# A change to a kernel

A Trainium2 kernel in raw Bass. Each change is traced through the code before it is run; then its result is given, and at the end why.

## The inputs

From the reference program:

~~~python
kernel_name = 'mk_gps_d2_gnn_r16_e8e491'
~~~

The reference program's inputs, by name, type and shape:

~~~text
x: float32 [625, 512]
src: int32 [10000]
dst: int32 [10000]
edge_type_2: int32 [10000]
L0_gnn_basis1: float32 [30, 512, 512]
L0_gnn_att1: float32 [2, 30]
L0_gnn_gate_w1: float32 [2, 512, 1]
L0_gnn_root1: float32 [512, 512]
L0_gnn_bias1: float32 [512]
L0_gnn_basis2: float32 [30, 512, 512]
L0_gnn_att2: float32 [2, 30]
L0_gnn_gate_w2: float32 [2, 512, 1]
L0_gnn_root2: float32 [512, 512]
L0_gnn_bias2: float32 [512]
L0_mix_kqv_w: float32 [512, 1536]
L0_mix_kqv_b: float32 [1536]
L0_mix_proj_w: float32 [512, 512]
L0_mix_proj_b: float32 [512]
L0_mix_n1_g: float32 [512]
L0_mix_n1_b: float32 [512]
L0_mix_n2_g: float32 [512]
L0_mix_n2_b: float32 [512]
L0_mix_mlp_w1: float32 [512, 512]
L0_mix_mlp_b1: float32 [512]
L0_mix_mlp_w2: float32 [512, 512]
L0_mix_mlp_b2: float32 [512]
L0_mix_w: float32 [256, 512]
L0_ffn_router_w: float32 [64, 512]
L0_ffn_w1: float32 [128, 512]
L0_ffn_b1: float32 [128]
L0_ffn_w2: float32 [512, 128]
L0_ffn_b2: float32 [512]
L1_gnn_norm1_g: float32 [512]
L1_gnn_norm1_b: float32 [512]
L1_gnn_norm2_g: float32 [512]
L1_gnn_norm2_b: float32 [512]
L1_gnn_W_conv: float32 [512, 512]
L1_gnn_b_conv: float32 [512]
L1_gnn_Wq: float32 [512, 512]
L1_gnn_Wk: float32 [512, 512]
L1_gnn_Wv: float32 [512, 512]
L1_gnn_Wo: float32 [512, 512]
L1_gnn_proj: float32 [256, 64]
L1_mix_w_qkv: float32 [1536, 512]
L1_mix_w_proj: float32 [512, 512]
L1_mix_b_proj: float32 [512]
L1_ffn_Wg: float32 [512, 8]
L1_ffn_bg: float32 [8]
L1_ffn_W1: float32 [8, 512, 2048]
L1_ffn_b1: float32 [8, 2048]
L1_ffn_W2: float32 [8, 2048, 512]
L1_ffn_b2: float32 [8, 512]
~~~

## The kernel

This version passes the check below. Parts that the changes do not touch are left out, as marked.

~~~python
import concourse.bass as bass
from concourse import mybir
from contextlib import ExitStack
N = 625
H = 512
NE = 10000
P = 125
TT = N // P
KT = H // 128
ET = NE // P
EU = 4
EG = ET // EU
# ... lines 13 to 17 left out
E1, F1 = 8, 2048
HEADS, DH = 8, 64
NA = 128
HALF = ((0, 312), (312, 313))
Y0 = 8
ROW = TT * H
COLW = 626
# ... lines 25 to 34 left out
PSUM_ORDER = [("rng", 1), ("A0", 8), ("hTa", 4), ("A2", 4), ("hTb", 1), ("xnTa", 3), ("A3", 4), ("xnTb", 2), ("A", 4),
              ("kq", 16), ("v", 5), ("wk", 3), ("xdk", 1), ("wq", 3),
              ("ks", 1), ("kptvA", 1), ("xdq", 1), ("kptvB", 1), ("qpT", 5), ("D", 1), ("pv", 2), ("proj", 5),
              ("h2Ta", 2), ("gate1", 1), ("h2Tb", 3), ("m1", 8),
              ("m2", 5), ("Z1", 16), ("h1T", 8), ("gate2", 1), ("h1r", 5), ("Z2b", 3), ("o2", 5),
              ("xfT", 5), ("rt", 1), ("hf", 2), ("pos", 1), ("fy", 5),
# ... lines 41 to 47 stand in the diff
def sum_order(layer):
    order = [(b, r) for b in range(NB - LAST * layer) for r in range(2)]
    return order + [(b, r) for r in range(2) for b in range(NB - LAST * layer, NB)]
SUM_AT = {(layer, b, r): 2 * NB * layer + i + 1 for layer in range(2) for i, (b, r) in enumerate(sum_order(layer))}
USE_OF = {}
for _n, (_layer, _b, _place) in enumerate(BASES):
    USE_OF[_layer, _b] = sum(at == _place for _, _, at in BASES[:_n]) + 1
A_BLOCK = [("A0", 0), ("A0", 4), ("A2", 0), ("A3", 0), ("A", 0)]
ROW_PARTS = ((0, 112), (112, 13))
TURNS = {"o2": (0, 1, 2, 4, 6), "xfT": (3, 5, 7, 8, 9)}
# ... lines 58 to 63 stand in the diff
for _n, _c in PSUM_ORDER:
    TILE0[_n] = _at
    _at += _c
ACT_READS = [("A0", 8), ("hTa", 4), ("A2", 4), ("hTb", 1), ("xnTa", 3), ("A3", 4), ("xnTb", 2), ("A", 4), ("kq", 16), ("v", 5), ("xdk", 1), ("wk", 5), ("ks", 1), ("kptvA", 1), ("xdq", 1), ("wq", 5),
             ("kptvB", 1), ("qpT", 5), ("pv", 2), ("h2Ta", 2), ("gate1", 1), ("h2Tb", 3), ("m1", 8), ("m2", 5),
             ("Z1", 16), ("h1T", 8), ("gate2", 1), ("h1r", 5), ("Z2", 16), ("xfT", 5), ("hf", 2),
             ("xn2a", 2), ("aq", 1), ("xn2b", 3), ("ak", 1), ("av", 1), ("ad", 1), ("uk", 8), ("xbw", 5), ("anT", 7), ("uq", 8), ("conv", 8), ("kv", 3),
             ("qfT", 4), ("xv", 5), ("atT", 1), ("ha", 1), ("xo", 8), ("xeT", 5), ("combT", 2)]
# ... lines 72 to 75 left out
def gps_two_layers(nc, I, out):
# ... lines 77 to 79 left out
    with ctx:
# ... lines 81 to 83 left out
        def S(name):
            if name not in sems:
                sems[name] = ctx.enter_context(nc.semaphore(name))
            return sems[name]
# ... lines 88 to 113 left out
        el_i = sb("el_i", [1, 16], i32)
        b2_split, ones_r = sb("b2_split", [33, H], f32r), sb("ones_r", [33, P], f32r)
        with ExitStack() as before:
# ... lines 117 to 121 left out
            weights = sb_before("weights", [128, 20736])
# ... lines 123 to 126 left out
        xe_hi, xe_lo = half[3], half[4]
        hid_hi, hid_lo = (sb(name, [128, 4, COLW], f32r) for name in ("hid_hi", "hid_lo"))
        sb("_rest_of_AT", [128, 2 * TT * N - 8 * COLW])
        sb("_raw_chunks", [128, 4096])
        ew_hi, ew_lo = (sb(name, [128, 4, 2048], f32r) for name in ("ew_hi", "ew_lo"))
# ... lines 132 to 136 left out
        def wmat(at, k=KT, n=H):
            return weights[:, at:at + k * n].rearrange("p (k n) -> p k n", k=k)
        z2_hi, z2_lo = (half[2], half[3]), (half[5], half[6])
        w2_hi = [t.rearrange("p (k n) -> p k n", k=KT) for t in (ew_hi[:, 1, :], ew_hi[:, 0, :])]
        w2_lo = [ew_hi[:, 2 + r, :].rearrange("p (k n) -> p k n", k=KT) for r in range(2)]
# ... lines 142 to 148 left out
        def rowvec(name, parts=P):
            return slot[7][0:parts, ROWS[name] * H:(ROWS[name] + 1) * H]
        def colvec(name, k):
            return cols[:, COL_AT[name] + k:COL_AT[name] + k + 1]
        x, xn, xnT = row(0), row(1), col(2)
        wrel = [[wmat(4096 + 2048 * (2 * l + r)) for r in range(2)] for l in range(2)]
        kqv_w = wmat(12288, KT, 3 * H)
        proj_w, mlp_w1, mlp_w2 = wmat(12288), wmat(14336), wmat(16384)
        root = [wmat(12288), wmat(12288)]
        prm_w = wmat(18432, KT, M)
        ffn_rt, ffn_w1, ffn_w2 = wmat(19456, KT, E0), wmat(19712, KT, F0), weights[:, 20224:20736]
        Wq, Wk, Wv, Wo = wmat(2048), wmat(8192), wmat(4096), wmat(6144)
        W_conv = wmat(0)
        projT = weights[:, 18432:18432 + M]
        Wg = wmat(20480, KT, E1)
        oh = slot[6][0:P, 0:438 * (EU + 1)].bitcast(f16)
        oh2 = slot[5][0:P, 0:438 * EU].bitcast(f16)
        oh_src = [[ring[:, 876 * u:876 * u + N] for u in range(EU)] for ring in (oh, oh2)]
        oh_dst = [[ring[:, 876 * u + 626:876 * u + 876] for u in range(EU)] for ring in (oh, oh2)]
# ... lines 168 to 171 left out
        dstf, relf = small[0:P, 480:560], small[0:P, 560:640]
        pres, gez = (tmp[0:P, i, 0:TT * ET // 2].bitcast(f16).rearrange("p (j t) -> p j t", j=TT) for i in range(2))
        rank2, held2 = (tmp[0:1, i, 256:256 + 2 * TT * EG].rearrange("p (i j q) -> p i j q", i=2, j=TT) for i in range(2))
        rg = small[0:1, 640:960]
# ... lines 176 to 182 stand in the diff
        conv_hi, conv_lo = (ew_lo[:, b, :].rearrange("p (k n) -> p k n", k=KT) for b in (1, 2))
        Z_AT = (5, 6)
        GATED = ((3, 4), (3, 1))
        h1 = col(4)
        def lin(t, name):
            return t[:, LIN[name], :].rearrange("p (k n) -> p k n", k=KT)
        def wait_split(eng, it, c, part=1):
            if c == 1:
                eng.wait_ge(S("ew_split1"), it + 1)
            else:
                eng.wait_ge(S("ew_split"), 14 * it + (2 * max(c - 1, 0) + part + 1))
        def raw1(c):
# ... lines 195 to 204 stand in the diff
        combT = half[6][0:72, 2, :]
        eb2_split = half[6][0:72, 3, 0:H]
        aqT = slot[1][:, 0:512].rearrange("p (k t) -> p k t", k=KT)
        akT = slot[1][:, 512:1024].rearrange("p (k t) -> p k t", k=KT)
# ... lines 209 to 214 left out
        xbw, xk_row, xv_row, xq, res = row(6), row(6), row(3), col(4), col(5)
# ... lines 216 to 227 left out
        hid = col(5)
        comb = small[0:P, 128:128 + TT * E1].rearrange("p (j e) -> p j e", j=TT)
# ... lines 230 to 236 left out
        HEAD_ORDER = [0, 2, 1, 3, 4, 6, 5, 7]
        def ub(stage, h):
            at = HEAD_ORDER.index(h)
            return B(stage, at // 2)[:, M * (at % 2):M * (at % 2) + M]
# ... lines 241 to 246 left out
        def B(stage, n=0):
            return bank[(TILE0[stage] + n) % 8]
        freed = {}
        for name, count in PSUM_ORDER:
            for n in range(count):
# ... lines 252 to 257 stand in the diff
        for n in range(3):
            freed[TILE0["wk"] + n] = ("wk", min(2 * n + 2, TT))
            freed[TILE0["wq"] + n] = ("wq", min(2 * n + 2, TT))
        for n in range(8):
            freed[TILE0["xo"] + n] = ("xo_low", n + 1)
            freed[TILE0["xpr"] + XP_TILE[n]] = ("xp", n + 1)
        for j in range(TT):
            freed[TILE0["xpr"] + X3_TILE[j]] = ("x3r", j + 1)
# ... lines 266 to 272 stand in the diff
                name, value = freed[g - 8]
                if name in READ0:
                    pe.wait_ge(S("act_read"), READ0[name] + value)
                else:
                    pe.wait_ge(S(name if name.endswith("_low") else name + "_out"), value)
            return B(stage, n)
        block = ctx.enter_context(nc.Block())
        @block.sync
        def _(sp):
            def load(dst, src, name):
                sp.dma_start(dst, src).then_inc(S(name), 16)
            x_rows = I["x"].rearrange("(j p) n -> p j n", p=P)
            for a, n in ROW_PARTS:
                load(edges[a:a + n, :, :], I["edges"][a:a + n, :, :], "edges_in")
            for a, n in ROW_PARTS:
                load(x[a:a + n, :, :], x_rows[a:a + n, :, :], "x_in")
            sp.wait_ge(S("x_in"), 32)
            load(kqv_w, I["L0_mix_kqv_w"].rearrange("(k p) n -> p k n", p=128), "kqv_in")
            load(prm_w, I["prm_wT"].rearrange("(k p) n -> p k n", p=128), "prm_in")
            load(gate_w[:, :, :, :], I["gate_w"], "gate_in")
            load(att[:, :, :, :], I["att"].partition_broadcast(128), "att_in")
            for name in ROWS:
                load(rowvec(name, 128), I["row_" + name].partition_broadcast(128), "rows_in")
            for i, name in enumerate(BIAS_ROWS):
                load(slot[7][64 * i:64 * i + 64, 0:H], I["row_" + name].partition_broadcast(64), "bias4_in")
            bases = [I[f"L0_gnn_basis{layer + 1}"].rearrange("b (k p) n -> b p k n", p=128) for layer in range(2)]
            user = {}
            for layer, b, at in BASES:
                if at in user:
                    sp.wait_ge(S("w_sum"), SUM_AT[user[at][0], user[at][1], 1])
                elif at == 18432:
                    sp.wait_ge(S("psum_full"), filled("wq", 3))
                elif at == 14336:
                    sp.wait_ge(S("psum_full"), filled("m1", 8))
                elif at == 16384:
                    sp.wait_ge(S("psum_full"), filled("m2", 5))
                user[at] = (layer, b)
                load(wmat(at), bases[layer][b], basis_sem(at))
            sp.wait_ge(S("w_sum"), SUM_AT[user[18432][0], user[18432][1], 1])
            load(ffn_rt, I["router_wT"].rearrange("(k p) n -> p k n", p=128), "ffn_in")
            load(ffn_w1, I["ffn_w1T"].rearrange("(k p) n -> p k n", p=128), "ffn_in")
            load(ffn_w2, I["ffn_w2T"], "ffn_in")
            sp.wait_ge(S("w_sum"), 4 * NB)
            load(W_conv, I["L1_gnn_W_conv"].rearrange("(k p) n -> p k n", p=128), "Wconv_in")
            load(Wq, I["L1_gnn_Wq"].rearrange("(k p) n -> p k n", p=128), "Wqkvo_in")
            sp.wait_ge(S("psum_full"), filled("o2", 5))
            load(Wk, I["L1_gnn_Wk"].rearrange("(k p) n -> p k n", p=128), "Wqkvo_in")
            load(Wv, I["L1_gnn_Wv"].rearrange("(k p) n -> p k n", p=128), "Wqkvo_in")
            load(Wo, I["L1_gnn_Wo"].rearrange("(k p) n -> p k n", p=128), "Wqkvo_in")
            load(projT[0:64, :], I["projT"], "projT_in")
            load(projT[64:128, :], I["projT"], "projT_in")
            load(small[0:P, 0:E1], I["L1_ffn_bg"].partition_broadcast(P), "Wg_in")
            load(eb1[:, :], I["eb1"], "eb_in")
            sp.wait_ge(S("psum_full"), filled("fy", 5))
            load(Wg, I["L1_ffn_Wg"].rearrange("(k p) n -> p k n", p=128), "Wg_in")
            sp.wait_ge(S("psum_full"), filled("ak", 1))
            sp.wait_ge(S("conv_split"), 1)
            w_lin = [I["w_projT"] if name == "proj" else I["w_qkvT"][:, H * QKV[name]:H * QKV[name] + H] for name in LIN_ORDER]
            for i in range(4):
                if i >= 2:
                    sp.wait_ge(S("lin_split"), i - 1)
# ... lines 334 to 352 stand in the diff
                e = sp.value_load(el_i[0:1, bass.ds(it + 1, 1)], min_val=0, max_val=E1 - 1)
                for c in range(8):
                    wait_split(sp, it + 1 if c >= 2 else it, (c + 6) % 8)
                    load_chunk(e, c)
            for j in range(TT):
                sp.wait_ge(S("x4"), TT * n_act + (j + 1))
                for a, n in ROW_PARTS:
                    sp.dma_start(out[P * j + a:P * j + a + n, :], x[a:a + n, j, :]).then_inc(S("stored"), 16)
            sp.wait_ge(S("stored"), 32 * TT)
        @block.gpsimd
        def _(pool):
# ... lines 364 to 427 left out
            pool.tensor_tensor(conv_lo, W_conv, conv_hi.bitcast(f32), ALU.subtract).then_inc(S("conv_split"), 1)
# ... lines 429 to 432 left out
            def split_linear(i, used):
                hi, lo = (t[:, LIN[LIN_ORDER[i]], :] for t in (ew_hi, ew_lo))
                raw = weights[:, 2048 * (i % 2):2048 * (i % 2) + 2048]
# ... lines 436 to 438 left out
                pool.tensor_tensor(lo, raw, hi.bitcast(f32), ALU.subtract).then_inc(S("lin_split"), 1)
            pool.wait_ge(S("kmax"), 1)
            pool.partition_all_reduce(amax_kr, amax_k, 128, bass.bass_isa.ReduceOp.max).then_inc(S("kmax_all"), 1)
# ... lines 442 to 447 left out
            link(pool.memset(xe_hi[:, :, N:COLW].bitcast(f32), 0.0))
            pool.memset(xe_lo[:, :, N:COLW].bitcast(f32), 0.0).then_inc(S("pads"), 1)
            pool.memset(eb2_split.bitcast(f32), 0.0).then_inc(S("pads"), 1)
            pool.wait_ge(S("eb2_high"), 2)
            pool.tensor_tensor(eb2_split[64:64 + E1, :], eb2, eb2_split[0:E1, :].bitcast(f32), ALU.subtract).then_inc(S("eb2_low"), 1)
# ... lines 453 to 455 left out
            for j in range(TT):
                pool.wait_ge(S("xe_col"), j + 1)
                pool.wait_ge(S("act_read"), READ0["xeT"] + j + 1)
                pool.tensor_tensor(xe_lo[:, :, P * j:P * j + P], col(2)[:, :, P * j:P * j + P],
# ... lines 460 to 472 stand in the diff
                act.dma_start(dst, src).then_inc(S(name), 16)
            step = [0]
            def link(ins):
                step[0] += 1
                ins.then_inc(S("act_step"), 1)
                act.wait_ge(S("act_step"), step[0])
            def sqrt_for(n, e):
                act.wait_ge(S("ln_var"), n + 1)
                act.activation(sd[:, :] if e == 2 else sd[0:P, :], mv[0:P, :, 1:2].rearrange("p j o -> p (j o)"), ACT.Sqrt,
                               bias=eps[0:P, e:e + 1]).then_inc(S("ln_std"), 1)
            def sqrt_of_tile(name, e, j):
                act.wait_ge(S(name + "_var"), j + 1)
                act.activation(sd[0:P, j:j + 1], mv[0:P, j, 1:2], ACT.Sqrt, bias=eps[0:P, e:e + 1]).then_inc(S(name + "_std"), 1)
# ... lines 486 to 488 left out
            def copy_out(stage, n, dst, src, func=ACT.Copy, **kw):
                act.wait_ge(S("psum_full"), filled(stage, n + 1))
                act.activation(dst, src, func, **kw).then_inc(S("act_read"), 1)
            load(cols[:, :], I["cols"], "cols_in")
            act.wait_ge(S("consts"), 1)
            act.wait_ge(S("x_in"), 32)
            for j in range(TT):
                ins = act.activation(xn[:, j, :], x[:, j, :], ACT.Copy, accum_out=x_sum[:, j:j + 1])
            link(ins)
            link(act.activation(x_mean, x_sum, ACT.Copy, scale=-1.0 / H))
# ... lines 499 to 501 left out
            act.activation(sd[0:P, :], x_sum, ACT.Sqrt, bias=eps[0:P, 0:1], scale=1.0 / H).then_inc(S("x_std"), 1)
            act.wait_ge(S("h_var"), 1)
            act.activation(sd[0:P, :], hv, ACT.Sqrt, bias=eps[0:P, 1:2], scale=1.0 / H).then_inc(S("h_std"), 1)
            for j in range(TT):
                act.activation(xn[:, j, :], x[:, j, :], ACT.Identity, scale=rs[0:P, j:j + 1], bias=nmr[:, j:j + 1]).then_inc(S("xn_row"), 1)
            act.wait_ge(S("h_rs"), 1)
            for j in range(TT):
                act.wait_ge(S("xn_row"), j + 1)
                act.activation(row(3)[:, j, :], xn[:, j, :], ACT.Copy, scale=hv[:, j:j + 1]).then_inc(S("h_row"), 1)
# ... lines 511 to 544 left out
            act.activation(bias4[:, :], slot[7][:, 0:H], ACT.Copy).then_inc(S("bias4_high"), 1)
# ... lines 546 to 548 left out
            def exps(w, xd, dst, xdv):
                copy_out(xd, 0, xdv, B(xd)[0:P, 0:TT])
                act.wait_ge(S("act_read"), READ0[xd] + 1)
                for j in range(TT):
                    act.wait_ge(S("psum_full"), filled(w, j // 2 + 1))
                    act.activation(dst[:, j, :], B(w, j // 2)[0:P, M * (j % 2):M * (j % 2) + M], ACT.Exp,
                                   bias=xdv[:, j:j + 1]).then_inc(S("act_read"), 1)
# ... lines 556 to 594 left out
            for r in range(2):
                if r:
                    act.wait_ge(S("x_y"), 80)
                for j in range(TT):
                    act.activation(row(3 + r)[:, j, :], xn[:, j, :], ACT.Copy, scale=gates[:, 0, j, r:r + 1]).then_inc(S("xg1"), 1)
# ... lines 600 to 602 left out
            for l, Z in enumerate(("Z1", "Z2")):
                if l == 1:
# ... lines 605 to 611 left out
                    for j in range(TT):
                        act.wait_ge(S("psum_full"), filled("h1r", j + 1))
                        act.activation(row(GATED[1][0])[:, j, :], B("h1r", j)[0:P, :], ACT.Copy, scale=gates[:, 1, j, 0:1]).then_inc(S("xg2"), 1)
                        copy_out("h1r", j, row(GATED[1][1])[:, j, :], B("h1r", j)[0:P, :], ACT.Copy, scale=gates[:, 1, j, 1:2])
                for n in range(16):
# ... lines 617 to 619 left out
                    else:
                        Z2_filled(act, n)
                        act.activation(col(Z_AT[r])[:, m, a:a + w], Z2_bank(n)[:, 0:w], ACT.Copy).then_inc(S("act_read"), 1)
                    if l == 1 and n % 8 == 7:
                        act.wait_ge(S("act_read"), READ0["Z2"] + n + 1)
                        act.activation(z2_hi[r][:, :, 0:N], col(Z_AT[r])[:, :, 0:N], ACT.Copy).then_inc(S("o2_high"), 1)
                    if l == 1 and n in (11, 13):
                        act.wait_ge(S("w_sum"), SUM_AT[1, NB - 1, (n - 11) // 2])
                        act.activation(w2_hi[(n - 11) // 2], wrel[1][(n - 11) // 2], ACT.Copy).then_inc(S("o2_high"), 1)
# ... lines 629 to 655 left out
            act.activation(sd[:, 0:KT], mv[:, 0:KT, 1:2].rearrange("p j o -> p (j o)"), ACT.Sqrt, bias=eps[:, 0:1]).then_inc(S("bn_std"), 1)
            for k in range(KT):
                act.wait_ge(S("bn1"), k + 1)
                act.activation(xb_hi[:, k, 0:N], col(3)[:, k, 0:N], ACT.Copy).then_inc(S("xb_high"), 1)
# ... lines 660 to 662 left out
            for h in HEAD_ORDER:
                act.activation(ke[:, h, :], ub("uk", h), ACT.Exp, bias=abias_k[:, h:h + 1]).then_inc(S("act_read"), 1)
# ... lines 665 to 669 left out
            for h in HEAD_ORDER:
                act.activation(qe[:, h, :], ub("uq", h), ACT.Exp, bias=abias_q[:, h:h + 1]).then_inc(S("act_read"), 1)
# ... lines 672 to 690 left out
            for n in range(8):
                m, (a, w) = by_half(n)
                copy_out("xo", n, hid_hi[:, m, a:a + w], B("xo", n)[:, 0:w])
            act.wait_ge(S("bn_var"), 2)
            act.activation(sd[:, 0:KT], mv[:, 0:KT, 1:2].rearrange("p j o -> p (j o)"), ACT.Sqrt, bias=eps[:, 0:1]).then_inc(S("bn_std"), 1)
            act.wait_ge(S("eb_in"), 32)
            act.wait_ge(S("pads"), 2)
            act.activation(eb2_split[0:E1, :], eb2, ACT.Copy).then_inc(S("eb2_high"), 1)
            act.activation(eb2_split[32:32 + E1, :], eb2, ACT.Copy).then_inc(S("eb2_high"), 1)
            for j in range(TT + 1):
                if j < TT:
                    sqrt_of_tile("xe_row", 0, j)
                if j:
                    tile = B("xeT", j - 1)[:, 0:KT * P].rearrange("p (k t) -> p k t", k=KT)
                    act.wait_ge(S("psum_full"), filled("xeT", j))
                    act.activation(col(2)[:, :, P * j - P:P * j], tile, ACT.Copy).then_inc(S("xe_col"), 1)
                    copy_out("xeT", j - 1, xe_hi[:, :, P * j - P:P * j], tile)
# ... lines 708 to 726 stand in the diff
                act.wait_ge(S("eh_out"), 32 * it + 1)
# ... lines 728 to 740 stand in the diff
        def _(dve):
            step = [0]
            def link(ins):
                step[0] += 1
# ... lines 745 to 747 left out
            def layernorm(src, dst, name, wait=None):
                for j in range(TT):
                    if wait:
                        dve.wait_ge(S(wait), j + 1)
# ... lines 752 to 759 left out
                for j in range(TT):
                    dve.tensor_scalar(dst[:, j, :], src[:, j, :], mv[0:P, j, 0:1], rs[0:P, j:j + 1],
                                      ALU.subtract, ALU.mult).then_inc(S(name), 1)
# ... lines 763 to 813 left out
            dve.tensor_tensor(pres[:, 0:TT - 1, :], gez[:, 0:TT - 1, :], gez[:, 1:TT, :], ALU.subtract).then_inc(S("presence"), 1)
# ... lines 815 to 853 left out
            def sum_bases(layer, first, last):
                for b, r in sum_order(layer)[first:last]:
                    at = place[layer, b]
                    dve.wait_ge(S(basis_sem(at)), 16 * USE_OF[layer, b])
# ... lines 858 to 873 left out
            dve.tensor_tensor(b2_split[32:33, :], rowvec("ffn_b2", 128)[32:33, :], b2_split[32:33, :].bitcast(f32),
                              ALU.subtract).then_inc(S("b2_split"), 1)
# ... lines 876 to 888 left out
            def y_row(j):
                dve.wait_ge(S(f"proj_bias{j}"), 16)
                dve.wait_ge(S("psum_full"), filled("proj", j + 1))
                dve.scalar_tensor_tensor(row(4)[:, j, :], B("proj", j)[0:P, :], rD[:, j:j + 1], row(3)[:, j, :],
                                         ALU.mult, ALU.add).then_inc(S("proj_out"), 1)
# ... lines 894 to 899 left out
            for i, r in ((1, 0), (2, 0), (3, 1), (4, 1)):
                dve.wait_ge(S("o2_high"), i)
                if i in (1, 4):
                    dve.tensor_tensor(z2_lo[r][:, :, 0:N], col(Z_AT[r])[:, :, 0:N], z2_hi[r][:, :, 0:N].bitcast(f32),
                                      ALU.subtract).then_inc(S("o2_low"), 1)
                else:
                    dve.tensor_tensor(w2_lo[r], wrel[1][r], w2_hi[r].bitcast(f32), ALU.subtract).then_inc(S("o2_low"), 1)
# ... lines 907 to 941 left out
            dve.tensor_tensor(T[1], T[0], mx8[:, :, 0:1].to_broadcast([P, TT, E0]), ALU.subtract).then_inc(S("gap"), 1)
# ... lines 943 to 964 left out
            def lower_half(k):
                dve.wait_ge(S("xb_high"), k + 1)
                dve.tensor_tensor(xb_lo[:, k, 0:N], col(3)[:, k, 0:N], xb_hi[:, k, 0:N].bitcast(f32), ALU.subtract).then_inc(S("xb_low"), 1)
# ... lines 968 to 976 left out
            dve.scalar_tensor_tensor(abias_k, adiag[:, 8:16], -1.0, amax_kr, ALU.mult, ALU.subtract).then_inc(S("phi_bias"), 1)
# ... lines 978 to 984 left out
            dve.scalar_tensor_tensor(abias_q, adiag[:, 0:8], -1.0, amax_q, ALU.mult, ALU.subtract).then_inc(S("phi_bias"), 1)
# ... lines 986 to 991 left out
            dve.tensor_tensor(hid_lo[:, :, 0:N], col(2)[:, :, 0:N], hid_hi[:, :, 0:N].bitcast(f32), ALU.subtract).then_inc(S("xn2_split"), 1)
# ... lines 993 to 999 left out
            def phi_min(n):
                dve.wait_ge(S("psum_full"), filled("xk", n + 1) if n < TT else filled("xq", n - TT + 1))
# ... lines 1002 to 1019 left out
            for n in range(2):
                dve.wait_ge(S("psum_full"), filled("at", n + 1))
# ... lines 1022 to 1043 left out
            for n in range(8):
                m, (a, w) = by_half(n)
                dve.wait_ge(S("act_read"), READ0["xo"] + n + 1)
                dve.tensor_tensor(hid_lo[:, m, a:a + w], B("xo", n)[:, 0:w], hid_hi[:, m, a:a + w].bitcast(f32),
                                  ALU.subtract).then_inc(S("xo_low"), 1)
# ... lines 1049 to 1065 left out
            U = [table(6, i, E1) for i in range(6)]
            dve.wait_ge(S("psum_full"), filled("el", 1))
            dve.wait_ge(S("Wg_in"), 32)
            dve.tensor_tensor(U[0], B("el")[0:P, 0:TT * E1].rearrange("p (j e) -> p j e", j=TT),
                              small[0:P, 0:E1].unsqueeze(1).to_broadcast([P, TT, E1]), ALU.add).then_inc(S("el_out"), 1)
            dve.wait_ge(S("el_out"), 1)
            largest(U[0])
            link(dve.tensor_tensor(U[1], U[0], mx8[:, :, 1:2].to_broadcast([P, TT, E1]), ALU.is_ge))
            sel = U[5].rearrange("p j e -> p (j e)")[:, 0:E1]
            dve.tensor_reduce(sel, U[1].rearrange("p j e -> p e j"), AX.X, ALU.add).then_inc(S("selected"), 1)
            dve.tensor_tensor(eexp, top2, top1, ALU.subtract).then_inc(S("gap"), 1)
            for i, (name, first) in enumerate((("y_mm", Y0), ("eh_out", 1), ("hid_split", 1))):
                dve.memset(small[0:1, 1015 + i:1016 + i], 0.0).then_inc(S(name), first)
            dve.wait_ge(S("psum_full"), filled("en", 1))
            key1, srt = small[0:1, 808:816], small[0:1, 816:824]
            dve.scalar_tensor_tensor(key1, B("en")[0:1, 0:E1], 0.5, rev, ALU.is_ge, ALU.mult).then_inc(S("en_out"), 1)
# ... lines 1082 to 1084 left out
            link(dve.tensor_scalar(key1, key1, float(E1), None, ALU.add))
            dve.tensor_copy(el_i[0:1, 0:8], key1).then_inc(S("elist"), 1)
            dve.wait_ge(S("elist"), 1)
            link(dve.tensor_scalar(srt, srt, 0.5, None, ALU.is_ge))
# ... lines 1089 to 1094 stand in the diff
            link(dve.tensor_tensor(b2, s1, eexp, ALU.mult))
            dve.tensor_tensor(U[2], U[2], bc(s1, E1), ALU.mult)
            link(dve.tensor_tensor(U[3], U[3], bc(b2, E1), ALU.mult))
            link(dve.tensor_tensor(comb, U[2], U[3], ALU.add))
            dve.wait_ge(S("pads"), 3)
            high, low, again = (comb72[:, :, 32 * i:32 * i + E1] for i in range(3))
            dve.tensor_copy(again, comb)
            link(dve.tensor_copy(high, comb))
            dve.tensor_tensor(low, comb, high.bitcast(f32), ALU.subtract).then_inc(S("comb"), 1)
            for j in range(TT):
                dve.wait_ge(S("psum_full"), filled("eb2", j + 1))
# ... lines 1106 to 1122 stand in the diff
                        dve.wait_ge(S("y_last"), (TT - 1) * it + j + 1)
                    else:
# ... lines 1125 to 1130 stand in the diff
                for i, (a, b) in enumerate(pairs):
                    ins = pe.matmul(out, a, b, start=i == 0, stop=i == len(pairs) - 1)
                return ins
            def tile_to_cols(stage, n, j, src, ready):
# ... lines 1135 to 1139 left out
            def cols_out(stage, w, at, act_in, tiles=KT, n0=0, k_in=KT):
                for m in range(tiles):
                    for hf, (a, wd) in enumerate(HALF):
                        n = n0 + 2 * m + hf
                        bk = claim(pe, stage, n)
                        group(bk[:, 0:wd], [(w[:, k, at + 128 * m:at + 128 * m + 128], act_in[:, k, a:a + wd])
                                            for k in range(k_in)]).then_inc(S("psum_full"), 1)
            def rows_out(stage, act_in, w, at=0, k_in=KT, width=H):
                for j in range(TT):
                    bk = claim(pe, stage, j)
                    group(bk[0:P, 0:width], [(act_in[:, k, P * j:P * j + P], w[:, k, at:at + width])
                                             for k in range(k_in)]).then_inc(S("psum_full"), 1)
            def split_cols(out, wh, wl, th, tl, m, a):
                w = 314 if a else 312
                return group(out[:, 0:w], [(wt[:, k, 128 * m:128 * m + 128], t[:, k, a:a + w]) for k in range(KT)
                                           for wt, t in ((wh, th), (wh, tl), (wl, th))])
            def split_rows_out(stage, name):
                wh, wl = lin(ew_hi, name), lin(ew_lo, name)
                for j in range(TT):
                    bk = claim(pe, stage, j)
                    group(bk[0:P, :], [(t[:, k, P * j:P * j + P], wt[:, k, :]) for k in range(KT)
                                       for t, wt in ((hid_hi, wh), (hid_hi, wl), (hid_lo, wh))]).then_inc(S("psum_full"), 1)
# ... lines 1162 to 1171 left out
            group(bk[0:1, 0:TT * ET], [(ones16[0:P, 0:1], pres.rearrange("p j t -> p (j t)"))]).then_inc(S("psum_full"), 1)
            for j in range(TT):
                stage, n = A_BLOCK[j]
                parts = [(B(stage, n + q), q // 2, HALF[q % 2]) for q in range(4)]
# ... lines 1176 to 1257 left out
            for c in range(2):
                bk = claim(pe, "pv", c)
                group(bk[:, :], [(vtkp[:, k, 128 * c:128 * c + 128], proj_w[:, k, :]) for k in range(KT)]).then_inc(S("psum_full"), 1)
# ... lines 1261 to 1268 left out
            for n in range(8):
# ... lines 1270 to 1272 left out
                group(bk[:, 0:w], [(mlp_w1[:, k, 128 * m:128 * m + 128], col(5)[:, k, a:a + w]) for k in range(KT)]).then_inc(S("psum_full"), 1)
# ... lines 1274 to 1362 left out
            cols_out("hf", ffn_w1, 0, col(2), tiles=1)
# ... lines 1364 to 1368 left out
            pe.wait_ge(S("act_read"), READ0["hf"] + 2)
            pe.wait_ge(S("b2_split"), 1)
            for j in range(TT):
                bk = claim(pe, "fy", j)
                group(bk[0:P, :], [(ones_r[:, :], b2_split[:, :]), (hfT[:, P * j:P * j + P], ffn_w2)]).then_inc(S("psum_full"), 1)
# ... lines 1374 to 1392 left out
            group(bk[:, :], [(col(2)[:, k, 0:NA], Wv[:, k, :]) for k in range(KT)]).then_inc(S("psum_full"), 1)
# ... lines 1394 to 1433 left out
            for n in range(8):
                m, (a, w) = n // 2, HALF[n % 2]
                bk = claim(pe, "conv", n)
                group(bk[:, 0:w], [(xbw[:, i, 128 * m:128 * m + 128], An[:, i, a:a + w]) for i in range(TT)]).then_inc(S("psum_full"), 1)
# ... lines 1438 to 1475 left out
            for n in range(8):
                m, (a, w) = by_half(n)
                split_cols(claim(pe, "xq", n), lin(ew_hi, "q"), lin(ew_lo, "q"), hid_hi, hid_lo, m, a).then_inc(S("psum_full"), 1)
            pe.wait_ge(S("xkv_out"), 1)
            for n in range(8):
# ... lines 1481 to 1483 left out
                group(bk[:, 0:w], [(kvb[:, m, :], xq[:, m, a:a + w])]).then_inc(S("psum_full"), 1)
            pe.wait_ge(S("lin_split"), 4)
            def projected(n):
# ... lines 1487 to 1489 left out
                split_cols(bk, lin(ew_hi, "proj"), lin(ew_lo, "proj"), hid_hi, hid_lo, m, a).then_inc(S("psum_full"), 1)
# ... lines 1491 to 1502 left out
            def expert_logits(j):
                pe.wait_ge(S("xe_col"), j + 1)
                return group(B("el")[0:P, E1 * j:E1 * j + E1], [(col(2)[:, k, P * j:P * j + P], Wg[:, k, :]) for k in range(KT)])
            pe.wait_ge(S("Wg_in"), 32)
            for j in range(TT):
                tile_to_cols("xeT", j, j, row(1), "xe_row")
                if j == 1:
                    claim(pe, "el")
                if j:
                    expert_logits(j - 1)
            expert_logits(TT - 1).then_inc(S("psum_full"), 1)
# ... lines 1514 to 1562 stand in the diff
_PLAIN = ["x", "L0_gnn_basis1", "L0_gnn_basis2", "L0_gnn_root1", "L0_gnn_root2", "L0_mix_kqv_w",
          "L0_mix_proj_w", "L0_mix_mlp_w1", "L0_mix_mlp_w2", "L1_gnn_Wq", "L1_gnn_Wk", "L1_gnn_Wv", "L1_gnn_Wo", "L1_gnn_W_conv",
          "L1_ffn_Wg", "L1_ffn_bg", "L1_ffn_W1", "L1_ffn_W2", "L1_ffn_b2"]
def kernel(**inputs):
    import numpy as _np
# ... lines 1568 to 1572 left out
    by_feature = dict({n: g[src] for n, src in _COLS.items()}, kq_b=g["L0_mix_kqv_b"][:2 * H])
# ... lines 1574 to 1584 left out
    laid["eb1"] = g["L1_ffn_b1"].reshape(E1, F1 // 128, 128).transpose(2, 0, 1).reshape(128, E1 * F1 // 128)
    for name, src in (("v_b", g["L0_mix_kqv_b"][2 * H:]), ("proj_b", g["L0_mix_proj_b"]), ("mlp_b2", g["L0_mix_mlp_b2"]),
# ... lines 1587 to 1597 left out
~~~

## The check

Each version is built for the chip and then run in the instruction-level simulator with its race detector on. The run must end, and the outputs must be finite and agree with the reference within bounds. A version can fail by a data race, a semaphore race, a deadlock, NaN or inf, wrong values, a read of memory that it has not written, or a refusal by the build. The simulator fills memory that was never written with NaN and refuses most reads of bytes that still belong to an earlier tile. The race detector takes semaphore waits and drains, with what follows from them, as order. Queue order serves between TensorE's matmuls and transposes, except in the row-tile case below; on another engine it does not order a compute instruction's write after an earlier compute instruction's read, whatever the distance. It also counts as data races, when nothing orders them, two engines on one PSUM bank and 32-partition quadrant, reads included; two matmuls from different row tiles of one tiling mode into one bank and quadrant; and two Pool instructions in which different Q7 cores both read or both write the same 16 partitions, the cores being counted from each operand's start partition. A wait on an engine's compute instruction covers its earlier compute instructions. Most reads of SBUF or PSUM bytes last written under another tensor's name are refused, padding included.

## Change 1, to the kernel above

~~~diff
--- before.py
+++ after.py
@@ -41,7 +41,7 @@
               ("xn2a", 2), ("aq", 1), ("xn2b", 3), ("ak", 1), ("av", 1), ("uk", 4), ("ad", 1), ("xbw", 5), ("anT", 7), ("uq", 4), ("conv", 8), ("kv", 3),
               ("qfT", 4), ("xk", 5), ("at", 2), ("xv", 5), ("atT", 1), ("xkv", 1), ("ha", 1),
               ("xq", 8), ("xo", 8), ("xpr", 13),
-              ("xeT", 5), ("el", 1), ("en", 1), ("combT", 2), ("eb2", 5), ("eh", 3)]
+              ("xeT", 5), ("el", 1), ("en", 1), ("eh", 3), ("wait", 3), ("combT", 2), ("again", 3), ("eb2", 5)]
 BASES = [(0, b, (0, 2048, 8192, 10240)[b % 4]) for b in range(NB)]
 BASES += [(1, b, at) for b, at in enumerate([18432, 0, 2048, 14336] + [(16384, 18432, 0, 2048, 14336)[b % 5] for b in range(NB - 4)])]
 LAST = 4
@@ -58,6 +58,7 @@
 XP_TILE, X3_TILE = (0, 1, 2, 3, 4, 6, 8, 9), (5, 7, 10, 11, 12)
 def by_half(n):
     return n % 4, HALF[n // 4]
+UNCOUNTED = {"combT": 6, "eb2": 9}
 def basis_sem(at):
     return f"basis_in{at // 2048}"
 TILE0, _at = {}, 0
@@ -176,7 +177,7 @@
         AT0 = AT[:, 0, :, :].rearrange("p j s -> p (j s)")
         AT1 = AT[:, 1, :, :].rearrange("p j s -> p (j s)")
         An = AT[:, 1, :, :]
-        LIN = {"k": 0, "v": 2, "q": 3, "proj": 1}
+        LIN = {"k": 0, "v": 2, "q": 1, "proj": 3}
         LIN_ORDER = ["k", "v", "q", "proj"]
         QKV = {"q": 0, "k": 1, "v": 2}
         xb_hi, xb_lo = half[5], half[3]
@@ -195,10 +196,15 @@
             return wmat(2048 * (c % 2), KT, 256)
         def raw2(c):
             return wmat(2048 * (c % 2) + 1024, 2, H)
+        candidates = weights[:, 2048:2048 + 1024 * E1].rearrange("p (q f) -> p q f", f=128)
+        def chunk_block(c):
+            return (c + 3) % 4
+        def first_part(t, f):
+            return t[:, chunk_block(0), 0:1024].rearrange("p (k f) -> p k f", k=KT)[:, :, 128 * f:128 * f + 128]
         def w1_half(t, f):
-            return t[:, f // 2 % 4, 0:1024].rearrange("p (k f) -> p k f", k=KT)[:, :, 128 * (f % 2):128 * (f % 2) + 128]
+            return t[:, chunk_block(f // 2), 0:1024].rearrange("p (k f) -> p k f", k=KT)[:, :, 128 * (f % 2):128 * (f % 2) + 128]
         def w2_half(t, f):
-            return t[:, f // 2 % 4, 1024 + H * (f % 2):1024 + H * (f % 2) + H]
+            return t[:, chunk_block(f // 2), 1024 + H * (f % 2):1024 + H * (f % 2) + H]
         eb1 = sb("eb1", [128, E1 * F1 // 128])
         eb1_now = sb("eb1_now", [128, F1 // 128])
         eb2 = slot[7][0:E1, 520:1032]
@@ -252,6 +258,7 @@
                 freed[TILE0[name] + n] = (name, n + 1)
         for n in range(3):
             freed[TILE0["Z2b"] + n] = ("Z2", 16)
+            freed[TILE0["wait"] + n] = ("xeT", n + 3)
         for n in range(4):
             freed[TILE0["uk"] + n] = ("uk", 2 * n + 2)
             freed[TILE0["uq"] + n] = ("uq", 2 * n + 2)
@@ -266,7 +273,7 @@
         def filled(stage, count):
             if stage in TURNS:
                 return TILE0["o2"] + TURNS[stage][count - 1] + 1
-            return TILE0[stage] + count
+            return TILE0[stage] + count - UNCOUNTED.get(stage, 0)
         def claim(pe, stage, n=0):
             g = TILE0[stage] + n
             if g >= 8:
@@ -334,19 +341,26 @@
                 load(wmat(2048 * (i % 2)), w_lin[i].rearrange("(k p) n -> p k n", p=128), f"lin_in{i % 2}")
             sp.wait_ge(S("psum_full"), filled("ha", 1))
             load(eb2, I["L1_ffn_b2"], "eb_in")
-            sp.wait_ge(S("elist"), 1)
+            sp.wait_ge(S("psum_full"), filled("xq", 8))
             sp.wait_ge(S("lin_split"), 4)
             w1v = I["L1_ffn_W1"].rearrange("e (k p) f -> e p k f", p=128)
+            for e in range(E1):
+                for f in range(2):
+                    load(candidates[:, 8 * e + 4 * f:8 * e + 4 * f + 4, :], w1v[e, :, :, 128 * f:128 * f + 128], "cand_in")
+            sp.wait_ge(S("elist"), 1)
             w2v = I["L1_ffn_W2"].rearrange("e (f p) n -> e p f n", p=128)
-            def load_chunk(e, c):
+            def load_chunk(e, c, first=False):
                 w1c, w2c = raw1(c), raw2(c)
-                sp.dma_start(w1c, w1v[bass.ds(e, 1), :, :, 256 * c:256 * c + 256].rearrange("o p k f -> (o p) k f")).then_inc(S(f"ew_in{c % 2}"), 16)
+                if not first:
+                    sp.dma_start(w1c, w1v[bass.ds(e, 1), :, :, 256 * c:256 * c + 256].rearrange("o p k f -> (o p) k f")).then_inc(S(f"ew_in{c % 2}"), 16)
                 sp.dma_start(w2c, w2v[bass.ds(e, 1), :, 2 * c:2 * c + 2, :].rearrange("o p f n -> (o p) f n")).then_inc(S(f"ew2_in{c % 2}"), 16)
             e = sp.value_load(el_i[0:1, 0:1], min_val=0, max_val=E1 - 1)
             for c in range(8):
-                if c >= 2:
+                if c == 1:
+                    sp.wait_ge(S("first_low"), 2)
+                elif c:
                     wait_split(sp, 0, c - 2)
-                load_chunk(e, c)
+                load_chunk(e, c, first=c == 0)
             sp.wait_ge(S("elist"), 2)
             n_act = sp.value_load(el_i[0:1, 8:9], min_val=2, max_val=E1)
             with sp.Fori(0, n_act - 1) as it:
@@ -460,13 +474,21 @@
                                    xe_hi[:, :, P * j:P * j + P].bitcast(f32), ALU.subtract).then_inc(S("xe_low"), 1)
             pool.wait_ge(S("elist"), 2)
             n_act = pool.value_load(el_i[0:1, 8:9], min_val=2, max_val=E1)
-            with pool.Fori(0, n_act) as it:
+            def lower_halves(it, first=False):
                 for c in (0, 2, 3, 4, 5, 6, 7):
                     for part in range(2):
+                        if first and c == part == 0:
+                            continue
                         at = 1024 * part
                         pool.wait_ge(S("ew_high"), 16 * it + (2 * c + part + 1))
-                        pool.tensor_tensor(ew_lo[:, c % 4, at:at + 1024], weights[:, 2048 * (c % 2) + at:2048 * (c % 2) + at + 1024],
-                                           ew_hi[:, c % 4, at:at + 1024].bitcast(f32), ALU.subtract).then_inc(S("ew_split"), 1)
+                        if first and c == 0:
+                            pool.wait_ge(S("first_low"), 2)
+                        ins = pool.tensor_tensor(ew_lo[:, chunk_block(c), at:at + 1024], weights[:, 2048 * (c % 2) + at:2048 * (c % 2) + at + 1024],
+                                                 ew_hi[:, chunk_block(c), at:at + 1024].bitcast(f32), ALU.subtract)
+                        ins.then_inc(S("ew_split"), 2 if first and c == 0 else 1)
+            lower_halves(0, first=True)
+            with pool.Fori(0, n_act - 1) as it:
+                lower_halves(it + 1)
         @block.scalar
         def _(act):
             def load(dst, src, name):
@@ -708,19 +730,45 @@
             act.wait_ge(S("gap"), 2)
             act.activation(eexp, eexp, ACT.Exp).then_inc(S("gap_exp"), 1)
             link(act.activation(small[0:1, 1010:1011], eps[0:1, 0:1], ACT.Silu))
+            act.wait_ge(S("elist"), 1)
+            act.wait_ge(S("cand_in"), 16 * 2 * E1)
+            e = act.value_load(el_i[0:1, 0:1], min_val=0, max_val=E1 - 1)
+            for f in range(2):
+                act.activation(first_part(ew_hi, f), candidates[:, bass.ds(8 * e + 4 * f, 4), :], ACT.Copy).then_inc(S("first_high"), 1)
+            act.activation(eb1_now[:, :], eb1[:, bass.ds(16 * e, 16)], ACT.Copy).then_inc(S("eb1_now"), 1)
             for n in range(2):
                 w = (500, 125)[n]
                 copy_out("combT", n, combT[:, 500 * n:500 * n + w], B("combT", n)[0:72, 0:w])
             act.wait_ge(S("elist"), 2)
             n_act = act.value_load(el_i[0:1, 8:9], min_val=2, max_val=E1)
-            def split_chunk(it, c):
+            def split_chunk(it, c, parts=(0, 1)):
                 act.wait_ge(S("y_mm"), 16 * it + 2 * c - 6 + Y0)
-                for part, name in enumerate(("ew_in", "ew2_in")):
-                    act.wait_ge(S(f"{name}{c % 2}"), 64 * it + 16 * (c // 2) + 16)
+                for part in parts:
+                    held = 16 if part == 0 and c % 2 == 0 else 0
+                    act.wait_ge(S(("ew_in", "ew2_in")[part] + str(c % 2)), 64 * it + 16 * (c // 2) + 16 - held)
                     at = 2048 * (c % 2) + 1024 * part
-                    act.activation(ew_hi[:, c % 4, 1024 * part:1024 * part + 1024], weights[:, at:at + 1024], ACT.Copy)\
+                    act.activation(ew_hi[:, chunk_block(c), 1024 * part:1024 * part + 1024], weights[:, at:at + 1024], ACT.Copy)\
                         .then_inc(S("ew_high"), 1)
-            with act.Fori(0, n_act) as it:
+            def silu(it, f):
+                for hf in range(2):
+                    a, w = ((0, 312), (312, 314))[hf]
+                    n = 2 * f + hf
+                    act.wait_ge(S("hid_split"), 16 * it + max(f - 3, 0) + 1)
+                    act.wait_ge(S("eh_mm"), 32 * it + n + 1)
+                    act.activation(hid[:, f % 4, a:a + w], B("eh", n % 3)[:, 0:w], ACT.Silu,
+                                   bias=eb1_now[:, f:f + 1]).then_inc(S("eh_out"), 1)
+            act.wait_ge(S("eh_out"), 1)
+            act.wait_ge(S("eb1_now"), 1)
+            for f in range(16):
+                silu(0, f)
+                if f == 0:
+                    split_chunk(0, 0, parts=(1,))
+                elif f < 4:
+                    split_chunk(0, f)
+                elif f % 2 == 0 and f < 12:
+                    split_chunk(0, f // 2 + 2)
+            with act.Fori(0, n_act - 1) as rest:
+                it = rest + 1
                 e = act.value_load(el_i[0:1, bass.ds(it, 1)], min_val=0, max_val=E1 - 1)
                 split_chunk(it, 0)
                 split_chunk(it, 1)
@@ -728,13 +776,7 @@
                 act.activation(eb1_now[:, :], eb1[:, bass.ds(16 * e, 16)], ACT.Copy).then_inc(S("eb1_now"), 1)
                 act.wait_ge(S("eb1_now"), it + 1)
                 for f in range(16):
-                    for hf in range(2):
-                        a, w = ((0, 312), (312, 314))[hf]
-                        n = 2 * f + hf
-                        act.wait_ge(S("hid_split"), 16 * it + max(f - 3, 0) + 1)
-                        act.wait_ge(S("eh_mm"), 32 * it + n + 1)
-                        act.activation(hid[:, f % 4, a:a + w], B("eh", n % 3)[:, 0:w], ACT.Silu,
-                                       bias=eb1_now[:, f:f + 1]).then_inc(S("eh_out"), 1)
+                    silu(it, f)
                     if f % 2 == 0 and f < 12:
                         split_chunk(it, f // 2 + 2)
         @block.vector
@@ -1089,6 +1131,11 @@
             link(dve.tensor_reduce(key1[:, 0:1], srt, AX.X, ALU.add))
             dve.tensor_copy(el_i[0:1, 8:9], key1[:, 0:1]).then_inc(S("elist"), 1)
             one_hots(U[0], E1, U[2:4], idx)
+            e = dve.value_load(el_i[0:1, 0:1], min_val=0, max_val=E1 - 1)
+            for f in range(2):
+                dve.wait_ge(S("first_high"), f + 1)
+                dve.tensor_tensor(first_part(ew_lo, f), candidates[:, bass.ds(8 * e + 4 * f, 4), :], first_part(ew_hi, f).bitcast(f32),
+                                  ALU.subtract).then_inc(S("first_low"), 1)
             dve.wait_ge(S("gap_exp"), 2)
             link(dve.tensor_scalar(s1, eexp, 1.0, None, ALU.add))
             link(dve.reciprocal(s1, s1))
@@ -1106,17 +1153,18 @@
                 dve.tensor_tensor(x[:, j, :], B("eb2", j)[0:P, :], x[:, j, :], ALU.add).then_inc(S("x4"), 1)
             dve.wait_ge(S("elist"), 2)
             n_act = dve.value_load(el_i[0:1, 8:9], min_val=2, max_val=E1)
-            with dve.Fori(0, n_act) as it:
-                e = dve.value_load(el_i[0:1, bass.ds(it, 1)], min_val=0, max_val=E1 - 1)
+            def second_chunk(it):
                 dve.wait_ge(S("ew_high"), 16 * it + 4)
-                dve.tensor_tensor(ew_lo[:, 1, :], weights[:, 2048:4096], ew_hi[:, 1, :].bitcast(f32), ALU.subtract).then_inc(S("ew_split1"), 1)
-                for f in range(16):
-                    dve.wait_ge(S("y_mm"), 16 * it + f - 3 + Y0)
-                    dve.wait_ge(S("eh_out"), 32 * it + 2 * f + 3)
-                    dve.tensor_copy(hid_hi[:, f % 4, :], hid[:, f % 4, :]).then_inc(S("hid_high"), 1)
-                    dve.wait_ge(S("hid_high"), 16 * it + f + 1)
-                    dve.tensor_tensor(hid_lo[:, f % 4, :], hid[:, f % 4, :], hid_hi[:, f % 4, :].bitcast(f32),
-                                      ALU.subtract).then_inc(S("hid_split"), 1)
+                dve.tensor_tensor(ew_lo[:, chunk_block(1), :], weights[:, 2048:4096], ew_hi[:, chunk_block(1), :].bitcast(f32),
+                                  ALU.subtract).then_inc(S("ew_split1"), 1)
+            def split_hidden(it, f):
+                dve.wait_ge(S("y_mm"), 16 * it + f - 3 + Y0)
+                dve.wait_ge(S("eh_out"), 32 * it + 2 * f + 3)
+                dve.tensor_copy(hid_hi[:, f % 4, :], hid[:, f % 4, :]).then_inc(S("hid_high"), 1)
+                dve.wait_ge(S("hid_high"), 16 * it + f + 1)
+                dve.tensor_tensor(hid_lo[:, f % 4, :], hid[:, f % 4, :], hid_hi[:, f % 4, :].bitcast(f32),
+                                  ALU.subtract).then_inc(S("hid_split"), 1)
+            def add_expert(it, e):
                 dve.wait_ge(S("x4"), TT * it + TT)
                 for j in range(TT):
                     if j < TT - 1:
@@ -1125,6 +1173,17 @@
                         dve.wait_ge(S("y_mm"), 16 * it + 16 + Y0)
                     dve.scalar_tensor_tensor(x[:, j, :], B("eb2", j)[0:P, :], comb[:, j, bass.ds(e, 1)], x[:, j, :],
                                              ALU.mult, ALU.add).then_inc(S("x4"), 1)
+            for f in range(16):
+                split_hidden(0, f)
+                if f == 1:
+                    second_chunk(0)
+            add_expert(0, e)
+            with dve.Fori(0, n_act - 1) as rest:
+                e = dve.value_load(el_i[0:1, bass.ds(rest + 1, 1)], min_val=0, max_val=E1 - 1)
+                second_chunk(rest + 1)
+                for f in range(16):
+                    split_hidden(rest + 1, f)
+                add_expert(rest + 1, e)
         @block.tensor
         def _(pe):
             def group(out, pairs):
@@ -1514,49 +1573,59 @@
             bk = claim(pe, "en")
             pe.wait_ge(S("selected"), 1)
             group(bk[0:1, 0:E1], [(ones[0:P, 0:1], table(6, 5, E1).rearrange("p j e -> p (j e)")[:, 0:E1])]).then_inc(S("psum_full"), 1)
+            for n in range(3):
+                claim(pe, "eh", n)
+            pe.wait_ge(S("xe_low"), 5)
+            def hidden(it, f, hf):
+                a, w = ((0, 312), (312, 314))[hf]
+                n = 2 * f + hf
+                pe.wait_ge(S("eh_out"), 32 * it + max(n - 2, 0) + 1)
+                wh, wl = w1_half(ew_hi, f), w1_half(ew_lo, f)
+                group(B("eh", n % 3)[:, 0:w], [(wt[:, k, :], xt[:, k, a:a + w]) for k in range(KT)
+                                                for wt, xt in ((wh, xe_hi), (wh, xe_lo), (wl, xe_hi))]).then_inc(S("eh_mm"), 1)
+            def output(it, f):
+                if f % 2 == 0:
+                    wait_split(pe, it, f // 2)
+                pe.wait_ge(S("hid_split"), 16 * it + f + 2)
+                for j in range(TT):
+                    hh, hl = (t[:, f % 4, P * j:P * j + P] for t in (hid_hi, hid_lo))
+                    products = ((hh, w2_half(ew_hi, f)), (hh, w2_half(ew_lo, f)), (hl, w2_half(ew_hi, f)))
+                    for i, (a, b) in enumerate(products):
+                        ins = pe.matmul(B("eb2", j)[0:P, :], a, b, start=f == 0 and i == 0, stop=f == 15 and i == 2)
+                    if f == 15 and j < TT - 1:
+                        ins.then_inc(S("y_last"), 1)
+                ins.then_inc(S("y_mm"), 1)
+            def expert(it, f0):
+                for f in range(f0, 16):
+                    if f % 2 == 0:
+                        wait_split(pe, it, f // 2, part=0)
+                    for hf in range(2):
+                        hidden(it, f, hf)
+                    if f == 1:
+                        pe.wait_ge(S("x4"), TT * it + TT)
+                    if f:
+                        output(it, f - 1)
+                output(it, 15)
+            pe.wait_ge(S("first_low"), 1)
+            hidden(0, 0, 0)
             pe.wait_ge(S("comb"), 1)
             for n in range(2):
                 bk = claim(pe, "combT", n)
                 for j in ((0, 1, 2, 3), (4,))[n]:
                     ins = pe.transpose(bk[0:72, P * (j % 4):P * (j % 4) + P], comb72[:, j, :].bitcast(f32), ident[0:P, 0:P])
                 ins.then_inc(S("psum_full"), 1)
+            hidden(0, 0, 1)
             pe.wait_ge(S("act_read"), READ0["combT"] + 2)
             pe.wait_ge(S("eb2_low"), 1)
             for j in range(TT):
                 bk = claim(pe, "eb2", j)
                 group(bk[0:P, :], [(combT[:, P * j:P * j + P], eb2_split)]).then_inc(S("psum_full"), 1)
-            for n in range(3):
-                claim(pe, "eh", n)
+            pe.wait_ge(S("first_low"), 2)
             pe.wait_ge(S("elist"), 2)
-            pe.wait_ge(S("xe_low"), 5)
             n_act = pe.value_load(el_i[0:1, 8:9], min_val=2, max_val=E1)
-            with pe.Fori(0, n_act) as it:
-                def output(f):
-                    if f % 2 == 0:
-                        wait_split(pe, it, f // 2)
-                    pe.wait_ge(S("hid_split"), 16 * it + f + 2)
-                    for j in range(TT):
-                        hh, hl = (t[:, f % 4, P * j:P * j + P] for t in (hid_hi, hid_lo))
-                        products = ((hh, w2_half(ew_hi, f)), (hh, w2_half(ew_lo, f)), (hl, w2_half(ew_hi, f)))
-                        for i, (a, b) in enumerate(products):
-                            ins = pe.matmul(B("eb2", j)[0:P, :], a, b, start=f == 0 and i == 0, stop=f == 15 and i == 2)
-                        if f == 15 and j < TT - 1:
-                            ins.then_inc(S("y_last"), 1)
-                    ins.then_inc(S("y_mm"), 1)
-                for f in range(16):
-                    if f % 2 == 0:
-                        wait_split(pe, it, f // 2, part=0)
-                    for hf, (a, w) in enumerate(((0, 312), (312, 314))):
-                        n = 2 * f + hf
-                        pe.wait_ge(S("eh_out"), 32 * it + max(n - 2, 0) + 1)
-                        wh, wl = w1_half(ew_hi, f), w1_half(ew_lo, f)
-                        group(B("eh", n % 3)[:, 0:w], [(wt[:, k, :], xt[:, k, a:a + w]) for k in range(KT)
-                                                        for wt, xt in ((wh, xe_hi), (wh, xe_lo), (wl, xe_hi))]).then_inc(S("eh_mm"), 1)
-                    if f == 1:
-                        pe.wait_ge(S("x4"), TT * it + TT)
-                    if f:
-                        output(f - 1)
-                output(15)
+            expert(0, 1)
+            with pe.Fori(0, n_act - 1) as rest:
+                expert(rest + 1, 0)
 _COLS = {"n1_g": "L0_mix_n1_g", "n1_b": "L0_mix_n1_b", "n2_g": "L0_mix_n2_g", "n2_b": "L0_mix_n2_b", "mlp_b1": "L0_mix_mlp_b1",
          "bias1": "L0_gnn_bias1", "ffn_b1": "L0_ffn_b1", "b_conv": "L1_gnn_b_conv", "g1": "L1_gnn_norm1_g", "b1n": "L1_gnn_norm1_b",
          "g2": "L1_gnn_norm2_g", "b2n": "L1_gnn_norm2_b", "b_proj": "L1_mix_b_proj"}
~~~

### Trace

1. Hunks in order.
   - PSUM_ORDER's tail becomes xeT, el, en, eh 3, wait 3, combT 2, again 3, eb2 5. UNCOUNTED subtracts 6 for combT and 9 for eb2 in `filled`.
   - LIN swaps the blocks of q and proj.
   - `candidates`, `chunk_block` and `first_part` are new. `w1_half` and `w2_half` use block (c+3)%4.
   - `freed` gets entries for the wait tiles.
   - SP loads 16 candidate pieces (`cand_in`) before `elist`, and skips W1 of chunk 0 for the first expert.
   - Pool's loop is peeled: first expert apart, chunk 0 part 0 skipped.
   - ACT makes `first_high` from the candidates, and its first expert is peeled, with `split_chunk(0, 0, parts=(1,))`.
   - DVE makes `first_low`, and its first expert is peeled with `second_chunk(0)` after f == 1.
   - PE has `hidden`, `output` and `expert`, with two hidden groups issued around combT.

2. PSUM slots. Let xeT start at s. Then xeT is s..s+4, el s+5, en s+6, eh s+7..s+9, wait s+10..12, combT s+13, s+14, again s+15..17, eb2 s+18..22. Modulo 8, eh holds banks s+7, s, s+1 and eb2 holds s+2..s+6, so they are disjoint. The claim of eb2 0..2 looks up wait n, freed as ("xeT", n+3), that is xeT tiles 2, 3, 4, which did use banks s+2..s+4. eb2 3 and 4 look up combT 0 and 1, and combT looks up el and en. The banks close.

3. `filled`. After en, psum_full equals TILE0["eh"], call it t. combT 1 gives t+6+1-6 = t+1. eb2 1 gives t+6+2+3+1-9 = t+3, the third increment after en. Both agree with PE's increments, as eh signals on `eh_mm` instead.

4. Candidates in memory. They cover weights 2048..10240: Wq, Wv, Wo and Wk, and raw lin chunk 1. The load waits for `filled("xq", 8)` and `lin_split` 4. xq comes after ha in PSUM_ORDER, so the attention weights have been read. `cand_in` reaches 16·16 = 256, and ACT waits for `16 * 2 * E1` = 256. The slice 8e+4f with length 4 ends at most at 64, the size of the q dimension. In bounds.

5. Does chunk 1's load overwrite candidates 0 and 1 (2048..4096) too early? SP has `sp.wait_ge(S("first_low"), 2)` at c == 1. DVE's second subtract is the second increment, and it came after `first_high` 2. Closed. Chunk 0's W2 goes to 1024..2048, outside the candidates.

6. Do the new block-3 writes hit proj weights still in use? ACT waits for `elist` 1, which follows `en_out`, which follows psum_full of en; en's matmul follows the projections in PE's program order, and the Trainium skill's tensor engine page states that MATMULs start and complete in program order. Closed. q now takes ew_lo block 1, which was conv_hi. The wait inside `split_linear` is left out, so nothing rests on it here.

7. Input semaphores. For the first expert ew_in0 is 0 after chunk 0. `held` = 16 for even-chunk part 0: chunk 2 waits for 16·1+16-16 = 16, the first ew_in0 load. For it = 1 and chunk 0 the threshold is 64+16-16 = 64 = 48 from chunks 2, 4, 6 plus 16. Consistent. ew_split: Pool's first signal counts 2, so expert 0 still totals 14. Consistent.

8. Is `ew_high` corrected in the same way? Its only printed increment is in `split_chunk`, 1 per part. `first_part(ew_hi, f)` increments `first_high`, not `ew_high`. The initial values set by DVE's memsets cover only `y_mm`, `eh_out` and `hid_split`. A left-out unchanged increment would have let the passing version's consumers through one part early, since its 16 signals per expert matched the thresholds exactly. So the first expert gives: chunk 0 part 1 → 1, chunk 1 → 2, 3, chunk 2 → 4, 5, and so on to 15.

9. Consumers of that count. Pool's chunk 0 part 1 waits for 0+1+1 = 2, a signal that arrives with chunk 1 part 0. DVE's `second_chunk(0)` waits for `16 * it + 4` = 4, which is reached only when ACT has split chunk 2 part 0. Pool's last part waits for 16 while expert 0 supplies 15. Do these merely delay, or close a cycle?

10. ACT's first trips. f = 0: `silu(0, 0)`, which needs eh_mm 2, both groups issued around combT; then chunk 0 part 1, ew_high = 1. f = 1: silu needs eh_mm 4. PE's `expert(0, 1)` starts at odd f = 1, which takes no `wait_split(part=0)`, so both groups for f = 1 run and eh_mm reaches 4 (the eh_out waits are met by ACT's earlier trips). ACT then calls `split_chunk(0, 1)`; y_mm is required at 2-6+8 = 4 and stands at 8. ew_high = 3.

11. f = 2: `silu(0, 2)` waits for eh_mm ≥ 5. PE, after f = 1, waits for x4 and then runs `output(0, 0)`: `wait_split(pe, 0, 0)` needs ew_split 2. Pool's chunk 0 part 1 has ew_high 3 ≥ 2 and first_low 2, so it gives 2. Then f = 2 runs `wait_split(pe, 0, 1, part=0)`, which for c == 1 is `eng.wait_ge(S("ew_split1"), it + 1)`, that is 1.

12. ew_split1 is raised only by DVE's `second_chunk`, and DVE sits at ew_high ≥ 4 with ew_high = 3. The fourth signal comes from ACT's `split_chunk(0, 2)`, which is issued after `silu(0, 2)` on the same queue, behind its wait for eh_mm 5. PE cannot give eh_mm 5 until ew_split1 is 1. The cycle is ACT → PE → DVE → ACT, and Pool adds no signal to any of the three. It holds on every schedule.

13. Even without that cycle, the total over n experts would be 16n-1 against Pool's last threshold of 16n, so the end would also hang.

14. Weighing: banks, candidate memory, `filled`, `ew_in` and `ew_split` close. The one signal missing from `ew_high` for the first part stops the first expert at f = 2, before any result is stored. The forecast is a deadlock.

Verdict before the run: it deadlocks (chance of passing: 4 in 100).

### Result

The version failed with a data race.

~~~text
RaceCondition: Single-core race (core 0)
READ(weights) without proper synchronization with prior op WRITE(ew_hi) which is Pool instruction #68, but this READ is only synchronized with Pool instructions through #67.
Prior Instruction I-605 :  PL TensorCopy wait:S[psum_full]>=176 out=[dt.float32r@ew_hi_set+2048:[[8192, 128], [1, 2048]]] in=[dt.float32@weights_set:[[20736, 128], [1, 2048]]]  update:S[pool_step]++1
Current Instruction I-5613 :  PE Matmult wait:S[act_read]>=203 out=[dt.float32@bank5_set:[[512, 128], [1, 128]]] in=[dt.float32@slot7_set+1032:[[2624, 128], [1, 128]], dt.float32@weights_set+6144:[[20736, 128], [1, 128]]] start_tensor_calc=True stop_tensor_calc=False tile_size=(128, 128) tile_position=(0, 0) 
~~~

## Trying a fix

I-605 is Pool #68: after `psum_full` 176 (`uq` full) it copies raw `weights` 0..2047 into `ew_hi` block 1. I-5613 is PE's matmul on bank 5, tile 205, so `ha` reading `Wo` at 6144, covered by Pool #67 only. By the allocations `ew_hi` likely begins at `weights` 4096, so block 1 is `Wo`. `LIN` moved q there, while its wait likely fitted block 3. Candidates reach 10239, so proj needs block 3 and the swap must stay. q's split needs `psum_full` 206, `ha` full; `split_linear` is the printed place. A second, hidden fault stands in steps 8 to 12: `ew_high` lacks one count, which chunk 0's part 1 can supply.

~~~diff
--- before.py
+++ after.py
@@ -448,4 +448,6 @@
                 hi, lo = (t[:, LIN[LIN_ORDER[i]], :] for t in (ew_hi, ew_lo))
                 raw = weights[:, 2048 * (i % 2):2048 * (i % 2) + 2048]
+                if LIN_ORDER[i] == "q":
+                    pool.wait_ge(S("psum_full"), filled("ha", 1))
                 pool.wait_ge(S(f"lin_in{i % 2}"), 16 * (i // 2) + 16)
                 pool.wait_ge(S("psum_full"), used)
@@ -749,5 +751,5 @@
                     at = 2048 * (c % 2) + 1024 * part
                     act.activation(ew_hi[:, chunk_block(c), 1024 * part:1024 * part + 1024], weights[:, at:at + 1024], ACT.Copy)\
-                        .then_inc(S("ew_high"), 1)
+                        .then_inc(S("ew_high"), 3 - len(parts))
             def silu(it, f):
                 for hf in range(2):
~~~

The new wait puts q's copy after `ha` has read `Wo`, and proj's split follows on Pool. `xq`, q's reader, comes after `ha`, so no cycle shows in the printed lines. A left-out Pool duty or `lin_split` wait needed before `ha` could still close one. `ew_high` now reaches 2, 4 and finally 16 in the first expert, as its consumers expect. Left-out aliases of the early hidden work remain a risk, but a pass is likelier. Chance of passing: 77 in 100.

The patched version passed the check.

The run passed, so the new wait and the corrected `ew_high` count suffice together; neither hunk was tested alone, and the patched version was not run on a chip. The patch cures both faults and gives up the overlap of q's split with the work up to `ha`. The wait said to fit block 3 was a guess at left-out lines.

## Why change 1 failed

Tensors that share SBUF bytes under two names need order between the last reader of the old name and the first writer of the new one. Before the change q's high halves went to block 3, columns 10240 to 12288 of `weights`, away from Wo, so no order with Wo's reader was needed.

The code settles the chip: two engines use the same SBUF bytes unordered, and the Trainium skill's overview calls unsynchronised concurrent access a real hazard, so the projection could read q's high halves.

For the second fault, work that skips a counted signal must make the count up elsewhere or have the later thresholds lowered to match, as `held` does for `ew_in0`; otherwise those thresholds come late or are out of reach.

The trace in hindsight. No step visited the overlap that the message reports. Step 6 asked whether "the new block-3 writes hit proj weights", and for q looked only at "ew_lo block 1, which was conv_hi"; it did not ask what lies under `ew_hi` block 1. Its remark on the wait inside `split_linear`, "nothing rests on it here", was false: the order of q's copy against `ha` rests on that wait, which the message shows as `psum_full` 176, thirty counts short of `ha`. Step 4 read candidates 2048 to 10240 as attention weights and a raw chunk, missing that columns 4096 onward are likely `ew_hi` blocks 0 to 2. Step 14 then closed "candidate memory". Both treated `weights` and `ew_hi` as separate tensors. `before`, `_raw_chunks` and `wmat(6144)` are printed and point to the overlap by addition, though the start of `weights` stands in lines left out. The candidates themselves were not at fault: the patched version leaves their lines as they are.

Steps 8 to 13 hold on recount, but the race stopped the check before that deadlock could show. The patched version does not have it: `3 - len(parts)` gives 2 for the lone part 1 of chunk 0, restoring the count.

To carry over. When a change moves a name to another block of a tensor allocated over a closed scope's memory, add up the column offsets and list what older name still has a reader or a writer in those bytes.
